# A change to a kernel

A Trainium2 kernel in raw Bass. Each change is traced through the code before it is run; then its result is given, and at the end why.

## The inputs

From the reference program:

~~~python
kernel_name = 'mk_conv_preact_d2_conv_nhwc128_r4_c935c3'
~~~

The reference program's inputs, by name, type and shape:

~~~text
x: float32 [16, 32, 32, 32]
L0_conv_ln_w: float32 [32]
L0_conv_ln_b: float32 [32]
L0_conv_Wq: float32 [32, 128]
L0_conv_Wk: float32 [32, 128]
L0_conv_Wv: float32 [32, 128]
L0_conv_Wg: float32 [32, 128]
L0_conv_bg: float32 [128]
L0_conv_Wo: float32 [128, 32]
L0_conv_bo: float32 [32]
L1_conv_alpha_in: float32 [1]
L1_conv_beta_in: float32 [1]
L1_conv_W_la: float32 [32, 32]
L1_conv_b_la: float32 [32]
L1_conv_W_ga: float32 [32, 32]
L1_conv_b_ga: float32 [32]
L1_conv_W_lb: float32 [32, 32]
L1_conv_b_lb: float32 [32]
L1_conv_W_gb: float32 [32, 32]
L1_conv_b_gb: float32 [32]
L1_conv_alpha_o: float32 [1]
L1_conv_beta_o: float32 [1]
L1_conv_W_go: float32 [32, 32]
L1_conv_b_go: float32 [32]
L1_conv_W_lo: float32 [32, 32]
L1_conv_b_lo: float32 [32]
~~~

## The kernel

This version passes the check below. Parts that the changes do not touch are left out, as marked.

~~~python
import concourse.bass as bass
from concourse import mybir
from contextlib import ExitStack
f32 = mybir.dt.float32
f16 = mybir.dt.float16
bf16 = mybir.dt.bfloat16
ACT = mybir.ActivationFunctionType
ALU = mybir.AluOpType
AX = mybir.AxisListType
N, L, D, H, C = 16, 32, 32, 8, 16
A2, A4 = 4, 8
SB = 4
NS = L // SB
# ... lines 14 to 17 left out
HI, LO = 0, 1
def build(nc, x, ln_w, ln_b, Wq, Wk, Wv, Wg, bg, Wo, bo, al_in, be_in, W_la, b_la, W_ga, b_ga,
          W_lb, b_lb, W_gb, b_gb, al_o, be_o, W_go, b_go, W_lo, b_lo, out):
    ctx = ExitStack()
    with ctx:
# ... lines 23 to 25 left out
        def sem(name):
            s = ctx.enter_context(nc.semaphore(name))
            sem_names[name] = s
            return s
        x_tok = sb("x_tok", [128, A2, L, D])
        xT = sb("xT", [128, NS * COLS])
        zc = sb("zc", [128, 2, A2, SB, D])
        sq = sb("sq", [128, 1024])
        sqx = sb("sqx", [128, COLS])
        zn_tok = sb("zn_tok", [128, 2, A2, D, SB, 2], f16)
        znT = sb("znT", [128, 2, COLS], f16)
        zbd = sb("zbd", [128, A2, 2, COLS], f16)
        Z = sb("Z", [128, 2, A4, A2, D, SB, 2], f16)
# ... lines 39 to 49 left out
        ident = sb("ident", [128, 128])
# ... lines 51 to 53 left out
        allsum = sb("allsum", [128, 2, 128])
# ... lines 55 to 69 left out
        w_bc = sb("w_bc", [128, D])
        b_bc = sb("b_bc", [128, D])
# ... lines 72 to 78 left out
        scrap = sb("scrap", [128, 1])
        minus_half = sb("minus_half", [128, D])
# ... lines 81 to 83 left out
        ln_rs = sb("ln_rs", [128, 2, A2 * SB])
        st1 = sb("st1", [128, 2, NS, N])
        w1_in = sb("w1_in", [128, A2, D])
        w2_in = sb("w2_in", [64, A2, D])
        w12_f = sb("w12_f", [128, 192])
        W1_bd = sb("W1_bd", [128, 2, 2, A2, 2, D], f16)
        Wgo_bd = sb("Wgo_bd", [128, 2, A2, D], f16)
        Wlo_bd = sb("Wlo_bd", [128, A2, D])
        b1_in = sb("b1_in", [128, 2, 2, D])
        b1_r = sb("b1_r", [128, 2, 2, 2, D])
        b1_s = sb("b1_s", [128, 3, 2, 2, D], bf16)
        B1 = sb("B1", [128, 2, A2, 2, D], bf16)
# ... lines 96 to 100 left out
        ksum2 = sb("ksum2", [128, 2])
# ... lines 102 to 111 left out
        bbd = [PP[:, :, :, :].rearrange("p k q m -> p (k q m)").bitcast(f32)
               .rearrange("p (n j c) -> p n j c", n=4, j=L), x_tok[:, :, :, :]]
        gt = [S_sb[:, 4 * k:4 * k + 4].rearrange("p q a n -> p (q a n)")
              .rearrange("p (a m c) -> p a m c", a=A2, m=2) for k in range(3)]
        x1_nfb = xT[:, :].rearrange("p (b f n) -> p b n f", f=A4, n=N)
        k_sb = og[:, :, :].rearrange("p h c -> p (h c)")
        kT = th[:, :, :, :].rearrange("p k h c -> p (k h c)")
        tg = Z[:, :, :, :, :, :, :].rearrange("p r f e d b k -> p (r f e d b k)").bitcast(f32)
        x2 = tg[:, 4096:8192]
        tg = tg[:, 0:4096]
# ... lines 122 to 128 stand in the diff
        PS = [ctx.enter_context(nc.psum_tensor(f"PS{i}", [128, 512], f32)) for i in range(8)]
        bank_tg = lambda i: PS[i % 3]
# ... lines 131 to 136 left out
        wts2_in = sem("wts2_in")
# ... lines 138 to 143 left out
        rsq_k = sem("rsq_k")
        gn_mm = sem("gn_mm")
# ... lines 146 to 158 stand in the diff
        zbd_ld = sem("zbd_ld")
        zT_mm = sem("zT_mm")
# ... lines 161 to 193 left out
        pj_ok = sem("pj_ok")
        bbd_ld = [sem("bbd_ld0"), sem("bbd_ld1")]
# ... lines 196 to 202 stand in the diff
        k_ok = sem("k_ok")
        ks_mm = sem("ks_mm")
        lo_mm = sem("lo_mm")
        lo_s = sem("lo_s")
        lo_g = sem("lo_g")
        x2_ok = [sem("x2_ok0"), sem("x2_ok1")]
# ... lines 209 to 218 stand in the diff
        def bcast(ap, axis, n):
            v = ap.unsqueeze(axis)
            return v.to_broadcast([n if i == axis else s for i, s in enumerate(v.shape)])
        def wait_zn(engine, j):
            if isinstance(j, int) and j == 0:
                engine.wait_ge(ln_0, LZ)
            else:
                engine.wait_ge(ln_z, LZ * j)
# ... lines 227 to 229 left out
        def sp_store(sp, j, par):
            wait_zn(sp, j)
            sp.dma_start(zn_dram.rearrange("n f s e m -> (n f) s (e m)")[:, bass.ds(j, 1)],
                         zn_tok[:, par].rearrange("p e d b k -> p (e d b k)").unsqueeze(1)).then_inc(zn_st[par], 16)
        def sp_period(sp, j, par, half, last=False):
# ... lines 235 to 237 left out
            for e in range(A2):
                rows = slice(D * e, D * e + D)
                sp.dma_start(zbd[rows, e], znT[rows]).then_inc(zbd_ld, 16)
# ... lines 241 to 245 left out
            for copy in range(2):
                for e in range(A2):
                    r0 = 64 * copy + N * e
# ... lines 249 to 252 left out
        def _(sp):
# ... lines 254 to 263 left out
            for r in range(2):
                rows = slice(64 * r, 64 * r + 64)
# ... lines 266 to 274 left out
            for m, b in enumerate((b_ga, b_gb, b_la, b_lb)):
                sp.dma_start(b1_in[0:65:32, m // 2, m % 2], b.partition_broadcast(3)).then_inc(wts2_in, 16)
            for k, b in ((Bgo, b_go), (Blo, b_lo)):
                sp.dma_start(col[:, k:k + 1], b.unsqueeze(0).to_broadcast([A2, D]).unsqueeze(2)).then_inc(wts2_in, 16)
            for k, v in ((Ain, al_in), (Bin, be_in), (Aout, al_o), (Bout, be_o)):
                sp.dma_start(col[:, k:k + 1], v.partition_broadcast(128)).then_inc(wts2_in, 16)
# ... lines 281 to 288 left out
            def bbd_load(g):
# ... lines 290 to 294 left out
                for n in range(4):
                    rows = slice(L * n, L * n + L)
# ... lines 297 to 310 stand in the diff
            bbd_load(2)
            k_move(1)
# ... lines 313 to 315 left out
            for i in range(NS):
                sp.wait_ge(x2_cp[i % 2], i // 2 + 1)
                sp.dma_start(out_dst[:, :, SB * D * i:SB * D * (i + 1)],
                             out_tok[:, :, SB * i:SB * (i + 1)].rearrange("p e b d -> p e (b d)")).then_inc(out_st, 16)
            sp.wait_ge(out_st, 16 * NS)
        def pool_ln_front(pool, j, par):
            z = zc[:, par].rearrange("p e b d -> p e (b d)").rearrange("p e (b d) -> p e b d", d=D)
            if not isinstance(j, int) or j >= 2:
                wait_zn(pool, j - 2)
            nc.gpsimd.tensor_tensor(z, x_tok[:, :, bass.ds(j * SB, SB), :],
                                    bcast(bcast(gn_r[:, :], 1, SB), 1, A2), ALU.mult).then_inc(ln_z, 1)
            pool.wait_ge(ln_z, LZ * (j - 1) + 1)
            zf = zc[:, par].rearrange("p e b d -> p (e b) d")
            nc.gpsimd.tensor_tensor(zf, zf, bcast(gn_sh[:, :], 1, A2 * SB), ALU.add).then_inc(ln_z, 1)
        def pool_ln_back(pool, j, par):
            zf = zc[:, par].rearrange("p e b d -> p (e b) d")
            pool.wait_ge(ln_v, LV * (j + 1))
            nc.gpsimd.tensor_tensor(ln_rs[:, par], ln_ve[:, par], minus_half[:, 0:A2 * SB], ALU.pow).then_inc(ln_z, 1)
            pool.wait_ge(ln_z, LZ * (j - 1) + 3)
            nc.gpsimd.tensor_tensor(zf, zf, bcast(ln_rs[:, par], 2, D), ALU.mult).then_inc(ln_z, 1)
            pool.wait_ge(ln_z, LZ * (j - 1) + 4)
            nc.gpsimd.tensor_tensor(zf, zf, bcast(w_bc[:, :], 1, A2 * SB), ALU.mult).then_inc(ln_z, 1)
# ... lines 338 to 344 stand in the diff
            pool.wait_ge(p_rec, 2 * m + ks[0] // 2 + 1)
            for k in ks:
                P = S_sb[:, 8 * k:8 * k + 8].rearrange("p q a n -> p (q a) n")
                nc.gpsimd.tensor_tensor(P, P, bcast(rden[:, 32 * k:32 * k + 32], 2, N), ALU.mult).then_inc(p_nrm, 1)
        def pool_plo(pool, m, ks):
            for k in ks:
                P = S_sb[:, 8 * k:8 * k + 8].rearrange("p q a n -> p q (a n)")
                pool.wait_ge(p_hi, 4 * m + k + 1)
                nc.gpsimd.tensor_tensor(P2[:, 8 * k:8 * k + 8, LO], P, P2[:, 8 * k:8 * k + 8, HI],
                                        ALU.subtract).then_inc(p_lo, 1)
        def pool_sqx(pool, s):
            pool.wait_ge(x1_ok, s + 1)
# ... lines 357 to 363 stand in the diff
            if stats:
                pool_sqx(pool, j - 3)
            if tail:
                pool_norm(pool, j - 1, (2, 3))
            if LN:
# ... lines 369 to 372 left out
        def z1_norm(engine, ops, g, done):
            for n in range(4 * g, 4 * g + 4):
                ops.tensor_scalar(z1f[g % 2][:, :, n % 4], xT[:, :].rearrange("p (b f n) -> p f b n", f=A4, n=N)[:, :, :, n],
                                  g2[:, 10, n:n + 1], g2[:, 11, n:n + 1], ALU.mult, ALU.add).then_inc(done, 1)
        def z1_low(engine, ops, g, done):
            halves = 2 if g == 0 else 1
            for k in range(halves):
                fs = slice(A4 // halves * k, A4 // halves * (k + 1))
# ... lines 381 to 387 stand in the diff
            zeros(Wgo_bd[:, :, :, :].rearrange("p l e d -> p (l e d)").bitcast(f32))
            zeros(Wlo_bd[:, :, :].rearrange("p e d -> p (e d)"))
# ... lines 390 to 437 stand in the diff
            seq = seqsum[:, :].rearrange("p (n f) -> p n f", f=A4)
            chn = chsum[:, :].rearrange("p (e c) -> p e c", c=D)
            nc.gpsimd.memset(ident[:, :], 0.0).then_inc(zeros_z, 1)
            nc.gpsimd.memset(seqsum[:, :], 1.0 / (L * L)).then_inc(zeros_z, 1)
# ... lines 442 to 444 left out
            nc.gpsimd.affine_select(out=ident[:, :], in_=ident[:, :], compare_op=ALU.not_equal, fill=1.0, base=0,
                                    pattern=[[-1, 128]], channel_multiplier=1).then_inc(zeros_z, 1)
            nc.gpsimd.affine_select(out=seq, in_=seq, compare_op=ALU.is_ge, fill=0.0, base=0,
                                    pattern=[[-A4, N], [0, A4]], channel_multiplier=1).then_inc(zeros_z, 1)
# ... lines 449 to 451 left out
            nc.gpsimd.affine_select(out=seq, in_=seq, compare_op=ALU.is_ge, fill=0.0, base=A4 - 1,
                                    pattern=[[A4, N], [0, A4]], channel_multiplier=-1).then_inc(zeros_z, 1)
            nc.gpsimd.affine_select(out=headmask[:, :], in_=headmask[:, :], compare_op=ALU.is_ge, fill=0.0, base=C - 1,
                                    pattern=[[C, H]], channel_multiplier=-1).then_inc(zeros_z, 1)
            for k in range(A2):
                if k:
                    pool.wait_ge(zeros_z, 10 + k)
                nc.gpsimd.affine_select(out=chn, in_=chn, compare_op=ALU.not_equal, fill=1.0 / (L * L), base=-D * k,
                                        pattern=[[0, A2], [-1, D]], channel_multiplier=1).then_inc(zeros_z, 1)
            nc.gpsimd.tensor_copy(ident16[:, :], ident[:, :]).then_inc(zeros_z, 1)
# ... lines 462 to 470 stand in the diff
                pool_period(pool, j, j % 2, tail=j >= 1, stats=False)
            with pool.Fori(0, LOOPS) as it:
                for i in range(2):
                    pool_period(pool, 2 * it + 3 + i, 1 - i)
            for j in range(NS - 1, NS + 2):
                pool_period(pool, j, j % 2, tail=j <= NS, LN=j < NS - 1)
            nc.gpsimd.memset(bbd[1].rearrange("p n j c -> p (n j c)"), 0.0).then_inc(bbd_z, 1)
            pool.wait_ge(u_mm, 8 * NS)
# ... lines 479 to 487 left out
            pool.wait_ge(k_ok, 5)
            nc.gpsimd.tensor_tensor(col[:, KR:KR + 1], col[:, RV:RV + 1], minus_half[:, 0:1], ALU.pow).then_inc(rsq_k, 1)
            for u in POOL_UNITS:
                pool.wait_ge(lo_g, UNITS.index(u) + 1)
                v = half_n(x2.rearrange("p (b n f) -> p b n f", n=N, f=A4), u)
                nc.gpsimd.tensor_tensor(v, v, half_n(x1_nfb, u), ALU.add).then_inc(x2_ok[0], 1)
# ... lines 494 to 500 stand in the diff
            else:
                act.wait_ge(ln_z, LZ * (j - 1) + 6)
            if not isinstance(j, int) or j >= 2:
                act.wait_ge(zn_st[par], 16 * half)
            nc.scalar.copy(zn_tok[:, par].rearrange("p e d b k -> p e b d k")[:, :, :, :, HI],
                           zc[:, par]).then_inc(ln_a, 1)
        def act_znT(act, j):
            if isinstance(j, int) and j in (1, 2):
# ... lines 509 to 512 left out
            nc.scalar.copy(dst, src).then_inc(zT_ok, 1)
        def j_is_late(j):
            return not isinstance(j, int) or j >= 3
        def act_period(act, j, par, half, tail=True, B=True, A=True, LN=True):
# ... lines 517 to 530 left out
            def t_high(hs):
                for h in hs:
                    act.wait_ge(t_mm, H * j + h + 1)
                    nc.scalar.copy(t_sb[:, HI, :, h], bank_tg(h)[:, :].rearrange("p (q i) -> p q i", i=N)).then_inc(t_hi, 1)
# ... lines 535 to 544 left out
            def PT_copy(k):
                act.wait_ge(pt_mm, 4 * s + k + 1)
                nc.scalar.copy(PT[:, 8 * k:8 * k + 8].rearrange("p q m -> p (q m)"),
# ... lines 548 to 550 left out
            if A and j_is_late(j):
                act_znT(act, j)
# ... lines 553 to 559 stand in the diff
            if A:
                t_high(range(H))
            if LN:
# ... lines 563 to 577 left out
        def _(act):
            act.wait_ge(zeros_z, 1)
            nc.scalar.activation(scrap[:, 0:1], minus_half[:, 0:1], ACT.Sqrt, scale=-1.0)
            for e in range(A2):
# ... lines 582 to 584 left out
                nc.scalar.activation(sq[:, :], x_tok[:, e].rearrange("p b d -> p (b d)"), ACT.Square).then_inc(sq_ok, 1)
                nc.scalar.copy(x_perm[:, :, e], x_tok[:, e]).then_inc(xp_ok, 1)
            def xT_copy(i):
                act.wait_ge(xT_mm, i + 1)
                nc.scalar.copy(xT[:, COLS * i:COLS * i + COLS].rearrange("p (b f n) -> p b f n", f=A4, n=N),
                               PS[2 + i % 2][:, :].rearrange("p (b n f) -> p b f n", f=A4, n=N)).then_inc(xT_ok, 1)
            for i in range(2):
# ... lines 592 to 608 stand in the diff
                              0.25).then_inc(wprep_a, 1)
            for g in range(A2):
                rows = slice(D * g, D * g + D)
                nc.scalar.copy(Wg_bd[rows, HI, :, g], wg_in[rows]).then_inc(wprep_a, 1)
# ... lines 613 to 621 stand in the diff
            with act.Fori(0, LOOPS) as it:
                for i in range(2):
                    act_period(act, 2 * it + 3 + i, 1 - i, it + 1 + i)
            for j in range(NS - 1, NS + 2):
                act_period(act, j, j % 2, j // 2, tail=j <= NS, A=j < NS, LN=j < NS - 1)
            nc.scalar.activation(scrap[:, 0:1], minus_half[:, 0:1], ACT.Sqrt, scale=-1.0)
            act.wait_ge(x1_ok, NS)
            act.wait_ge(x1_st, 2 * (NS - 1))
            nc.scalar.activation(sqx[:, :], xT[:, (NS - 1) * COLS:], ACT.Square).then_inc(x1_sq, 1)
            act.wait_ge(g2_ok, 12)
            nc.scalar.activation(g2[:, 6], g2[:, 5], ACT.Sqrt).then_inc(rsq, 1)
            nc.scalar.activation(scrap[:, 0:1], minus_half[:, 0:1], ACT.Tanh)
            def z1_high(g):
                if g == 0:
                    act.wait_ge(z1_m[0], 4)
                else:
                    act.wait_ge(z1_m[1], 4 * g)
                halves = 2 if g == 0 else 1
                for k in range(halves):
# ... lines 641 to 651 stand in the diff
                        act.wait_ge(pj_ok, 2 * (i - 2))
                    nc.scalar.activation(gt[i % 3].rearrange("p a m c -> p (a m c)"), PS[i % 3][:, 0:256],
                                         ACT.Tanh, scale=0.5).then_inc(pj_th, 1)
            def k_copies(g):
                if g == 0:
                    act.wait_ge(z1_l[1], 2)
# ... lines 658 to 665 stand in the diff
                    nc.scalar.activation(sq[:, 512 * h:512 * h + 512], PS[3 + i % 4][:, :], ACT.Square,
                                         accum_out=ksum[:, 1, i:i + 1]).then_inc(k_sq, 1)
# ... lines 668 to 675 left out
            def out_gates(js):
                for j in js:
                    act.wait_ge(go_mm, j + 1)
                    nc.scalar.activation(tg[:, 512 * j:512 * j + 512], PS[j % 3][:, :], ACT.Tanh,
                                         bias=col[:, BGH:BGH + 1], scale=0.5).then_inc(go_th, 1)
            out_gates(range(0, 4))
            k_copies(3)
# ... lines 683 to 689 stand in the diff
                act.wait_ge(x2_mm, i + 1)
                nc.scalar.copy(out_tok[:, :, SB * i:SB * i + SB].rearrange("p e b d -> p b e d"),
                               PS[1 + i % 3][:, :].rearrange("p (b e d) -> p b e d", b=SB, e=A2)).then_inc(x2_cp[0], 1)
        def dve_ln_centre(dve, j, par):
            z = zc[:, par].rearrange("p e b d -> p (e b) d")
            if isinstance(j, int) and j == 0:
                dve.wait_ge(ln_0, 2)
            else:
                dve.wait_ge(ln_z, LZ * (j - 1) + 2)
            nc.vector.tensor_reduce(ln_mu[:, par], z, op=ALU.add, axis=AX.X).then_inc(ln_v, 1)
            dve.wait_ge(ln_v, LV * j + 1)
# ... lines 701 to 707 stand in the diff
            nc.vector.tensor_scalar(ln_ve[:, par], ln_var[:, par], 1.0 / D, EPS, ALU.mult, ALU.add).then_inc(ln_v, 1)
        def dve_sums(dve, m, ks):
            for k in ks:
                dve.wait_ge(s_exp, 4 * m + k + 1)
                nc.vector.tensor_reduce(sums[:, 32 * k:32 * k + 32], S_sb[:, 8 * k:8 * k + 8]
                                        .rearrange("p q a n -> p (q a) n"), op=ALU.add, axis=AX.X).then_inc(p_sum, 1)
        def dve_stats(dve, s):
            dve.wait_ge(x1_ok, s + 1)
            nc.vector.tensor_reduce(st1[:, 0, bass.ds(s, 1)].rearrange("p s n -> p (s n)"),
                                    xT[:, bass.ds(s * COLS, COLS)].rearrange("p (q n) -> p n q", n=N),
                                    op=ALU.add, axis=AX.X).then_inc(x1_st, 1)
            dve.wait_ge(x1_sq, s + 1)
            nc.vector.tensor_reduce(st1[:, 1, bass.ds(s, 1)].rearrange("p s n -> p (s n)"),
                                    sqx[:, :].rearrange("p (q n) -> p n q", n=N),
                                    op=ALU.add, axis=AX.X).then_inc(x1_st, 1)
# ... lines 723 to 727 left out
        def dve_period(dve, j, par, tail=True, B=True, A=True, LN=True, stats=True):
            s, m = j - 2, j - 1
            for i, k in enumerate((0, 2)):
# ... lines 731 to 733 left out
                                          bank_b(k)[:, :].bitcast(f16)).then_inc(pt_ok[0], 1)
                if tail:
# ... lines 736 to 746 stand in the diff
                                        t_sb[:, HI, :, h], ALU.subtract).then_inc(t_lo, 1)
            for k in range(HP if B else 0):
                dve.wait_ge(o_mm, HP * s + k + 1)
                dve.wait_ge(g_th, HP * s + k + 1)
                nc.vector.scalar_tensor_tensor(out=og[:, k], in0=th[:, par, k], scalar=1.0, in1=bank_b(k)[:, :],
                                               op0=ALU.add, op1=ALU.mult).then_inc(o_ok, 1)
            for k in range(4 if A else 0):
                S = bank_s(k)[:, :].rearrange("p (r n) -> p r n", n=N)
# ... lines 755 to 759 left out
                nc.vector.tensor_tensor(S_sb[:, 8 * k:8 * k + 8].rearrange("p q a n -> p (q a) n"), S,
                                        bcast(nmax[:, k % 2], 2, N), ALU.subtract).then_inc(s_sub, 1)
# ... lines 762 to 765 left out
            if B:
                dve.wait_ge(w_mm, s + 1)
                v = xT[:, bass.ds(s * COLS, COLS)]
# ... lines 769 to 774 stand in the diff
        def _(dve):
            zero(A_bd[:, :, :, :, :].rearrange("p k h e d -> p (k h e d)").bitcast(f32))
            zero(Wg_bd[:, :, :, :, :].rearrange("p k h e c -> p (k h e c)").bitcast(f32))
            zero(Wv_bd[:, :, :, :].rearrange("p h e c -> p (h e c)"))
            zero(b1_in[:, :, :, :].rearrange("p k m d -> p (k m d)")).then_inc(zeros_w, 1)
            for e in range(A2):
                dve.wait_ge(x_in[e], 16)
                nc.vector.tensor_reduce(gn_part[:, 0, :, e], x_tok[:, e].rearrange("p b d -> p d b"), op=ALU.add,
# ... lines 783 to 788 left out
            nc.vector.tensor_reduce(gn_sum[:, :, :], gn_part[:, :, :, :], op=ALU.add, axis=AX.X).then_inc(gn_ok, 1)
# ... lines 790 to 792 left out
            nc.vector.tensor_tensor(gn_tmp[:, 0], gn_mv[:, 0], gn_mv[:, 0], ALU.mult).then_inc(gn_ok, 1)
            dve.wait_ge(gn_ok, 7)
            nc.vector.scalar_tensor_tensor(out=gn_tmp[:, 1], in0=gn_mv[:, 1], scalar=EPS, in1=gn_tmp[:, 0],
                                           op0=ALU.add, op1=ALU.subtract).then_inc(gn_ok, 1)
            dve.wait_ge(gn_ok, 8)
            nc.vector.reciprocal(gn_tmp[:, 2], gn_tmp[:, 1]).then_inc(gn_ok, 1)
            dve.wait_ge(wT_mm, 1)
            nc.vector.tensor_copy(wqT[:, :, :], bcast(PS[4][:, 0:D], 1, A2)).then_inc(wprep, 1)
            nc.vector.tensor_copy(wkT[:, :], PS[4][:, D:2 * D]).then_inc(wprep, 1)
            dve.wait_ge(rsq, 1)
            nc.vector.scalar_tensor_tensor(out=gn_sh[:, :], in0=gn_mv[:, 0], scalar=-1.0, in1=gn_r[:, :],
                                           op0=ALU.mult, op1=ALU.mult).then_inc(gn_ok, 1)
            zf = zc[:, 0].rearrange("p e b d -> p (e b) d")
            nc.vector.tensor_tensor(zc[:, 0], x_tok[:, :, 0:SB, :], bcast(bcast(gn_r[:, :], 1, SB), 1, A2),
                                    ALU.mult).then_inc(ln_0, 1)
            dve.wait_ge(ln_0, 1)
            dve.wait_ge(gn_ok, 10)
            nc.vector.tensor_tensor(zf, zf, bcast(gn_sh[:, :], 1, A2 * SB), ALU.add).then_inc(ln_0, 1)
            dve_ln_centre(dve, 0, 0)
            dve.wait_ge(wprep, 1)
            dve.wait_ge(zeros_z, NZ_MASKS)
# ... lines 814 to 819 stand in the diff
            dve.wait_ge(wts_in, WTS)
# ... lines 821 to 846 stand in the diff
                for i in range(2):
                    dve_period(dve, 2 * it + 3 + i, 1 - i)
            for j in range(NS - 1, NS + 2):
                dve_period(dve, j, j % 2, tail=j <= NS, A=j < NS, LN=j < NS - 1)
            dve_stats(dve, NS - 1)
# ... lines 852 to 854 left out
            dve.wait_ge(x1_st, 2 * NS)
# ... lines 856 to 865 left out
            nc.vector.tensor_scalar(col[:, BGH:BGH + 1], col[:, Bgo:Bgo + 1], 0.5, None, ALU.mult).then_inc(g2_ok, 1)
# ... lines 867 to 879 left out
            for i in range(4 * A4):
                g, f = divmod(i, A4)
# ... lines 882 to 885 left out
                lin = PS[i % 3][:, 256:512].rearrange("p (a m c) -> p a m c", a=A2, m=2)
                for m, dst in ((0, a_buf), (1, b_buf)):
# ... lines 888 to 894 stand in the diff
                dve.wait_ge(k_ok, n)
            dve.wait_ge(k_cp, 8)
            dve.wait_ge(k_sq, 8)
            kstep(1, nc.vector.tensor_reduce(ksum2[:, :], ksum[:, :, :], op=ALU.add, axis=AX.X))
            dve.wait_ge(ks_mm, 1)
            kstep(2, nc.vector.tensor_copy(g2[:, 0, 0:2], PS[7][:, 0:2]))
            kstep(3, nc.vector.tensor_tensor(col[:, T0:T0 + 1], g2[:, 0, 0:1], g2[:, 0, 0:1], ALU.mult))
            kstep(4, nc.vector.tensor_tensor(col[:, V:V + 1], g2[:, 0, 1:2], col[:, T0:T0 + 1], ALU.subtract))
# ... lines 903 to 913 left out
            for i, u in enumerate(UNITS):
                dve.wait_ge(lo_s, i + 1)
                nc.vector.scalar_tensor_tensor(out=unit(x2, u), in0=unit(tg, u), scalar=1.0, in1=unit(x2, u),
                                               op0=ALU.add, op1=ALU.mult).then_inc(lo_g, 1)
# ... lines 918 to 926 left out
        def mm(o, l, r, start=True, stop=True):
            return nc.tensor.matmul(o, l, r, start=start, stop=stop)
# ... lines 929 to 932 left out
        def pe_znT(pe, j, par):
            wait_zn(pe, j)
            if not isinstance(j, int) or j >= 3:
                pe.wait_ge(x1_ok, j - 2)
            zt = bank_w[:, :].bitcast(f16)
            tok = zn_tok[:, par].rearrange("p e d b k -> p (e d) b k")
            for k in (HI, LO):
                for b in range(SB):
                    at = 128 * (SB * k + b)
                    last = nc.tensor.transpose(zt[:, at:at + 128], tok[:, :, b, k], ident16[:, :])
            last.then_inc(zT_mm, 1)
# ... lines 944 to 1041 left out
        def _(pe):
# ... lines 1043 to 1046 left out
            last.then_inc(wT_mm, 1)
            pe.wait_ge(xp_ok, A2)
            for i in range(NS):
                if i >= 2:
                    pe.wait_ge(xT_ok, i - 1)
                for b in range(SB):
                    last = nc.tensor.transpose(PS[2 + i % 2][:, 128 * b:128 * b + 128], x_perm[:, SB * i + b].rearrange("p e d -> p (e d)"), ident[:, :])
                last.then_inc(xT_mm, 1)
                if i == 1:
# ... lines 1056 to 1075 stand in the diff
                for i in range(2):
# ... lines 1077 to 1083 stand in the diff
            mm(PS[1][:, 0:1], allsum[:, 0], col[:, V:V + 1]).then_inc(g2_mm, 1)
            mm(PS[2][:, 0:1], Wlo_bd[:, :, :].rearrange("p e d -> p (e d)"), ones_col[:, :]).then_inc(g2_mm, 1)
            pe.wait_ge(g2_ok, 10)
            def project(g):
                for f in range(A4):
                    i = A4 * g + f
                    if f == 0 or i == A4 // 2:
# ... lines 1091 to 1101 left out
                    mm(o, zz[HI], W[LO], False, True).then_inc(pj_mm, 1)
            def triangle(g):
                pe.wait_ge(bbd_ld[g % 2], 64 * (g // 2 + 1))
                for h in range(2):
# ... lines 1106 to 1108 left out
                    for c in range(16 * h, 16 * h + 16):
                        c8, c4 = divmod(c, 4)
# ... lines 1111 to 1120 left out
            def out_gates(js):
                for j in js:
                    if j < 3:
                        pe.wait_ge(pj_ok, 64)
                    else:
                        pe.wait_ge(go_th, j - 2)
                    split_mm(PS[j % 3][:, :], [Wgo_bd[:, p].rearrange("p e d -> p (e d)") for p in (HI, LO)],
                             [z1[p].rearrange("p f n b -> p b n f")[:, SB * j:SB * j + SB] for p in (HI, LO)]
# ... lines 1129 to 1145 stand in the diff
                    pe.wait_ge(x2_ok[0], 2 + i // 2)
                    pe.wait_ge(x2_ok[1], 2 + i // 2)
                if i >= 3:
                    pe.wait_ge(x2_cp[(i - 3) % 2], (i - 3) // 2 + 1)
                for b in range(SB):
                    at = 128 * (SB * i + b)
                    last = nc.tensor.transpose(PS[1 + i % 3][:, 128 * b:128 * b + 128], x2[:, at:at + 128], ident[:, :])
# ... lines 1153 to 1175 left out
~~~

## The check

Each version is built for the chip and then run in the instruction-level simulator with its race detector on. The run must end, and the outputs must be finite and agree with the reference within bounds. A version can fail by a data race, a semaphore race, a deadlock, NaN or inf, wrong values, a read of memory that it has not written, or a refusal by the build. The simulator fills memory that was never written with NaN and refuses most reads of bytes that still belong to an earlier tile.

## Change 1, to the kernel above

~~~diff
--- before.py
+++ after.py
@@ -122,7 +122,7 @@
         half_n = lambda v, u: v[:, L // 2 * (u % 2):L // 2 * (u % 2) + L // 2, 4 * (u // 2):4 * (u // 2) + 4]
         unit = lambda v, u: half_n(v.rearrange("p (b n f) -> p b n f", n=N, f=A4), u).rearrange("p b n f -> p b (n f)")
         kT_bnf = kT.rearrange("p (f n b) -> p b n f", f=A4, n=N)
-        bank_lo = lambda u: PS[(7, 0, 3, 4, 5, 6, 7, 0)[PE_UNITS.index(u)]]
+        bank_lo = lambda u: PS[(7, 0, 3, 4, 5, 6, 7, 0)[UNITS.index(u)]]
         out_tok = u_sb[:, :, :, :].rearrange("p h q i -> p (h q i)").rearrange("p (a b d) -> p a b d", a=A2, b=L)
         zn_dram = nc.dram_tensor("zn_dram", [N, A4, NS, A2, D * SB * 2], f16, kind="Internal").ap()
         k_dram = nc.dram_tensor("k_dram", [D, A4, A2, N * L], f32, kind="Internal").ap()
@@ -146,13 +146,15 @@
         wT_mm = sem("wT_mm")
         wprep = sem("wprep")
         wprep_a = sem("wprep_a")
-        wprep_p = sem("wprep_p")
+        zeros_w2 = sem("zeros_w2")
+        wprep2 = sem("wprep2")
         xp_ok = sem("xp_ok")
         xT_mm = sem("xT_mm")
         xT_ok = sem("xT_ok")
         ln_0 = sem("ln_0")
         ln_z = sem("ln_z")
         ln_v = sem("ln_v")
+        ln_q = sem("ln_q")
         ln_a = sem("ln_a")
         zn_st = [sem("zn_st0"), sem("zn_st1")]
         Z_ld = [sem("Z_ld0"), sem("Z_ld1")]
@@ -196,7 +198,7 @@
         k_mm = sem("k_mm")
         k_cp = sem("k_cp")
         k_sq = sem("k_sq")
-        k_st = sem("k_st")
+        k_st = [sem("k_st0"), sem("k_st1")]
         kT_ld = [sem(f"kT_ld{g}") for g in range(4)]
         go_mm = sem("go_mm")
         go_th = sem("go_th")
@@ -209,10 +211,9 @@
         x2_mm = sem("x2_mm")
         x2_cp = [sem("x2_cp0"), sem("x2_cp1")]
         out_st = sem("out_st")
-        LZ, LV, LA = 7, 4, 2
+        LZ, LV = 7, 4
         LOOPS = (NS - 4) // 2
-        PE_UNITS = (0, 2, 4, 1, 3, 5, 6, 7)
-        UNITS = (0, 2, 4, 1, 6, 3, 5, 7)
+        UNITS = (0, 2, 4, 1, 3, 5, 6, 7)
         POOL_UNITS = (0, 2, 1, 3)
         NZ_MASKS, NZ_Z = 15, 3
         WTS, WTS2 = 16 * 11, 16 * 16
@@ -297,14 +298,17 @@
                     sp.dma_start(bbd[g % 2][rows, n].rearrange("p j c -> p (j c)"),
                                  b_buf[g % 2][rows].rearrange("p j c -> p (j c)")).then_inc(bbd_ld[g % 2], 16)
             def k_move(g):
-                sp.wait_ge(k_cp, 2 * (g + 1))
-                sp.dma_start(k_dram.rearrange("(c8 c4) f e m -> c4 (f e) c8 m", c4=4)[:, :, :, 128 * g:128 * g + 128]
-                             .rearrange("c4 i c8 m -> (c4 i) c8 m"),
-                             k_sb.rearrange("p (h c m) -> p h c m", h=2, c=8)[:, g % 2]).then_inc(k_st, 16)
-                sp.wait_ge(k_st, 16 * (g + 1))
-                for e in range(A2):
-                    sp.dma_start(kT.rearrange("p (f m) -> p f m", f=A4)[D * e:D * e + D, :, 128 * g:128 * g + 128],
-                                 k_dram[:, :, e, 128 * g:128 * g + 128]).then_inc(kT_ld[g], 16)
+                for h in range(2):
+                    sp.wait_ge(k_cp, 2 * g + h + 1)
+                    sp.dma_start(k_dram.rearrange("(h c8 c4) f e m -> h c4 (f e) c8 m", c4=4, h=2)[h, :, :, :, 128 * g:128 * g + 128]
+                                 .rearrange("c4 i c8 m -> (c4 i) c8 m"),
+                                 k_sb.rearrange("p (s h c m) -> p s h c m", s=2, h=2, c=4)[:, g % 2, h]).then_inc(k_st[h], 16)
+                for h in range(2):
+                    sp.wait_ge(k_st[h], 16 * (g + 1))
+                    for e in range(A2):
+                        r0 = D * e + D // 2 * h
+                        sp.dma_start(kT.rearrange("p (f m) -> p f m", f=A4)[r0:r0 + D // 2, :, 128 * g:128 * g + 128],
+                                     k_dram[D // 2 * h:D // 2 * h + D // 2, :, e, 128 * g:128 * g + 128]).then_inc(kT_ld[g], 16)
             bbd_load(0)
             bbd_load(1)
             k_move(0)
@@ -338,7 +342,7 @@
             pool.wait_ge(ln_z, LZ * (j - 1) + 5)
             nc.gpsimd.tensor_tensor(zf, zf, bcast(b_bc[:, :], 1, A2 * SB), ALU.add).then_inc(ln_z, 1)
         def pool_ln_low(pool, j, par):
-            pool.wait_ge(ln_a, LA * (j + 1))
+            pool.wait_ge(ln_a, j + 1)
             hl = zn_tok[:, par].rearrange("p e d b k -> p e b d k")
             nc.gpsimd.tensor_tensor(hl[:, :, :, :, LO], zc[:, par], hl[:, :, :, :, HI], ALU.subtract).then_inc(ln_z, 1)
         def pool_norm(pool, m, ks):
@@ -357,7 +361,7 @@
             v = xT[:, bass.ds(s * COLS, COLS)]
             nc.gpsimd.tensor_tensor(sqx[:, :], v, v, ALU.mult).then_inc(x1_sq, 1)
         def pool_period(pool, j, par, tail=True, LN=True, stats=True):
-            if LN:
+            if LN and not (isinstance(j, int) and j == 0):
                 pool_ln_front(pool, j + 1, 1 - par)
             if tail:
                 pool_norm(pool, j - 1, (0, 1))
@@ -381,7 +385,7 @@
                 engine.wait_ge(z1_h, g + k + 1 + (g > 0))
                 ops.tensor_tensor(z1[LO][:, fs, 4 * g:4 * g + 4], z1f[g % 2][:, fs], z1[HI][:, fs, 4 * g:4 * g + 4],
                                   ALU.subtract).then_inc(done, 1)
-        def pool_weights2(pool):
+        def pool_clear2():
             zeros = lambda v: nc.gpsimd.memset(v, 0.0)
             zeros(B1[:, :, :, :, :].rearrange("p k e m d -> p (k e m d)").bitcast(f32))
             zeros(W1_bd[:, :, :, :, :, :].rearrange("p l k e m d -> p (l k e m d)").bitcast(f32))
@@ -390,48 +394,7 @@
             nc.gpsimd.memset(ones_bf[:, :], 1.0)
             nc.gpsimd.memset(ones_col[:, :], 1.0)
             nc.gpsimd.memset(allsum[:, 0], 1.0 / (A2 * N * D))
-            nc.gpsimd.memset(allsum[:, 1], 1.0 / (N * L * L * D)).then_inc(wprep_p, 1)
-            pool.wait_ge(wts2_in, WTS2)
-            pool.wait_ge(wprep_p, 1)
-            nc.gpsimd.tensor_scalar(b1_in[:, 1], b1_in[:, 1], 0.5, None, ALU.mult).then_inc(wprep_p, 1)
-            n = 2
-            rest = b1_in[:, :, :, :]
-            for r in range(3):
-                pool.wait_ge(wprep_p, n)
-                nc.gpsimd.tensor_copy(b1_s[:, r], rest).then_inc(wprep_p, 1)
-                n += 1
-                pool.wait_ge(wprep_p, n)
-                if r < 2:
-                    nc.gpsimd.tensor_tensor(b1_r[:, r], rest, b1_s[:, r], ALU.subtract).then_inc(wprep_p, 1)
-                    n += 1
-                    rest = b1_r[:, r]
-            for r in range(3):
-                row = slice(32 * r, 32 * r + 1)
-                nc.gpsimd.tensor_copy(B1[row, :, :, :, :].rearrange("p k e m d -> p k e (m d)"),
-                                      bcast(b1_s[row, r].rearrange("p k m d -> p k (m d)"), 2, A2)).then_inc(wprep_p, 1)
-            n += 3
-            pool.wait_ge(wprep_a, 1)
-            for g in range(A2):
-                rows = slice(D * g, D * g + D)
-                for kind in range(2):
-                    nc.gpsimd.tensor_copy(W1_bd[rows, HI, kind, g].rearrange("p m d -> p (m d)"),
-                                          w12_f[rows, 64 * kind:64 * kind + 64]).then_inc(wprep_p, 1)
-                nc.gpsimd.tensor_copy(Wgo_bd[rows, HI, g], w12_f[rows, 128:160]).then_inc(wprep_p, 1)
-                nc.gpsimd.tensor_copy(Wlo_bd[rows, g], w12_f[rows, 160:192]).then_inc(wprep_p, 1)
-            n += 16
-            pool.wait_ge(wprep_p, n)
-            for g in range(A2):
-                rows = slice(D * g, D * g + D)
-                for kind in range(2):
-                    nc.gpsimd.tensor_tensor(W1_bd[rows, LO, kind, g].rearrange("p m d -> p (m d)"),
-                                            w12_f[rows, 64 * kind:64 * kind + 64],
-                                            W1_bd[rows, HI, kind, g].rearrange("p m d -> p (m d)"),
-                                            ALU.subtract).then_inc(wprep_p, 1)
-                nc.gpsimd.tensor_tensor(Wgo_bd[rows, LO, g], w12_f[rows, 128:160], Wgo_bd[rows, HI, g],
-                                        ALU.subtract).then_inc(wprep_p, 1)
-            assert n + 12 == WPREP2
-            pool.wait_ge(wprep_p, WPREP2)
-        WPREP2 = 1 + 1 + 5 + 3 + 16 + 12
+            nc.gpsimd.memset(allsum[:, 1], 1.0 / (N * L * L * D)).then_inc(zeros_w2, 1)
         @block.gpsimd
         def _(pool):
             nc.gpsimd.memset(minus_half[:, :], -0.5).then_inc(zeros_z, 1)
@@ -462,9 +425,10 @@
             nc.gpsimd.memset(zbd[:, :, :, :].rearrange("p e k c -> p (e k c)").bitcast(f32), 0.0).then_inc(zeros_z, 1)
             for k in range(2):
                 nc.gpsimd.memset(Z[:, k].rearrange("p f e d b k -> p (f e d b k)").bitcast(f32), 0.0).then_inc(zeros_z, 1)
-            pool_weights2(pool)
+            pool_clear2()
             pool.wait_ge(gn_ok, 10)
             pool.wait_ge(wts_in, WTS)
+            pool_ln_front(pool, 1, 1)
             pool.wait_ge(ln_v, LV)
             nc.gpsimd.tensor_tensor(ln_rs[:, 0], ln_ve[:, 0], minus_half[:, 0:A2 * SB], ALU.pow).then_inc(ln_0, 1)
             for j in range(3):
@@ -494,7 +458,7 @@
         def act_ln_square(act, j, par):
             act.wait_ge(ln_v, LV * j + 2)
             nc.scalar.activation(sq[:, 0:512], zc[:, par].rearrange("p e b d -> p (e b d)"),
-                                 ACT.Square).then_inc(ln_a, 1)
+                                 ACT.Square).then_inc(ln_q, 1)
         def act_ln_high(act, j, par, half):
             if isinstance(j, int) and j == 0:
                 act.wait_ge(ln_0, 6)
@@ -553,7 +517,7 @@
             if B:
                 PT_copy(3)
                 u_copies(range(4))
-            if LN:
+            if LN and not (isinstance(j, int) and j == 0):
                 act_ln_square(act, j + 1, 1 - par)
             if B:
                 u_copies(range(4, 8))
@@ -592,17 +556,16 @@
                 xT_copy(i)
             act.wait_ge(gn_ok, 9)
             nc.scalar.activation(gn_r[:, :], gn_tmp[:, 2], ACT.Sqrt).then_inc(rsq, 1)
-            for i in range(2, 4):
+            for i in range(2, 6):
                 xT_copy(i)
-            act.wait_ge(wT_mm, 3)
-            nc.scalar.mul(w12_f[:, 64:128], PS[6][:, 64:128], 0.5)
-            nc.scalar.copy(w12_f[:, 0:64], PS[6][:, 0:64])
-            nc.scalar.copy(w12_f[:, 128:192], PS[6][:, 128:192]).then_inc(wprep_a, 1)
-            for i in range(4, NS):
+            act_ln_square(act, 0, 0)
+            nc.scalar.activation(scrap[:, 0:1], minus_half[:, 0:1], ACT.Tanh)
+            for i in range(6, NS):
                 xT_copy(i)
             act.wait_ge(wts_in, WTS)
             nc.scalar.mul(bg_h[:, :], bg_in[:, :], 0.5).then_inc(wprep_a, 1)
-            act.wait_ge(wT_mm, 4)
+            act_ln_square(act, 1, 1)
+            act.wait_ge(wT_mm, 2)
             for g in range(A2):
                 rows = slice(D * g, D * g + D)
                 nc.scalar.mul(A_bd[rows, HI, :, g], PS[1][rows, 0:256].rearrange("p (h d) -> p h d", h=H),
@@ -613,9 +576,11 @@
             for g in range(A2):
                 rows = slice(D * g, D * g + D)
                 nc.scalar.copy(Wv_bd[rows, :, g], wv_in[rows]).then_inc(wprep_a, 1)
-            act_ln_square(act, 0, 0)
-            nc.scalar.activation(scrap[:, 0:1], minus_half[:, 0:1], ACT.Tanh)
             act_ln_high(act, 0, 0, 0)
+            act.wait_ge(wT_mm, 4)
+            nc.scalar.mul(w12_f[:, 64:128], PS[6][:, 64:128], 0.5)
+            nc.scalar.copy(w12_f[:, 0:64], PS[6][:, 0:64])
+            nc.scalar.copy(w12_f[:, 128:192], PS[6][:, 128:192]).then_inc(wprep_a, 1)
             act_znT(act, 0)
             for j in range(3):
                 act_period(act, j, j % 2, j // 2, tail=j >= 1, B=j >= 2)
@@ -641,11 +606,10 @@
                     fs = slice(A4 // halves * k, A4 // halves * (k + 1))
                     nc.scalar.copy(z1[HI][:, fs, 4 * g:4 * g + 4], z1f[g % 2][:, fs]).then_inc(z1_h, 1)
             z1_high(0)
-            z1_high(1)
             def gates(g):
                 for f in range(A4):
-                    if g == 0 and f in (3, 7):
-                        z1_high(2 + f // 4)
+                    if A4 * g + f in (2, 6, 10):
+                        z1_high((A4 * g + f) // 4 + 1)
                     i = A4 * g + f
                     act.wait_ge(pj_mm, i + 1)
                     if i >= 3:
@@ -658,8 +622,8 @@
                 for h in range(2):
                     i = 2 * g + h
                     act.wait_ge(k_mm, i + 1)
-                    if h == 0 and g >= 2:
-                        act.wait_ge(k_st, 16 * (g - 1))
+                    if g >= 2:
+                        act.wait_ge(k_st[h], 16 * (g - 1))
                     dst = k_sb.rearrange("p (s c m) -> p s c m", s=2, c=8)[:, g % 2, 4 * h:4 * h + 4]
                     nc.scalar.activation(dst.rearrange("p c m -> p (c m)"), PS[3 + i % 4][:, :], ACT.Identity,
                                          accum_out=ksum[:, 0, i:i + 1]).then_inc(k_cp, 1)
@@ -683,7 +647,7 @@
             out_gates(range(4, 8))
             act.wait_ge(k_ok, 12)
             for u in UNITS:
-                act.wait_ge(lo_mm, PE_UNITS.index(u) + 1)
+                act.wait_ge(lo_mm, UNITS.index(u) + 1)
                 nc.scalar.activation(unit(x2, u), bank_lo(u)[:, :].rearrange("p (b m) -> p b m", m=32),
                                      ACT.Identity, bias=col[:, CV:CV + 1], scale=col[:, KS:KS + 1]).then_inc(lo_s, 1)
             for i in range(0, NS, 2):
@@ -701,7 +665,7 @@
             nc.vector.scalar_tensor_tensor(out=z, in0=bcast(ln_mu[:, par], 2, D), scalar=-1.0 / D, in1=z,
                                            op0=ALU.mult, op1=ALU.add).then_inc(ln_v, 1)
         def dve_ln_rstd(dve, j, par):
-            dve.wait_ge(ln_a, LA * j + 1)
+            dve.wait_ge(ln_q, j + 1)
             nc.vector.tensor_reduce(ln_var[:, par], sq[:, 0:512].rearrange("p (t d) -> p t d", d=D), op=ALU.add,
                                     axis=AX.X).then_inc(ln_v, 1)
             dve.wait_ge(ln_v, LV * j + 3)
@@ -736,11 +700,15 @@
                     dve_sums(dve, m, (2 + i,))
             if tail:
                 dve_reciprocal(dve, m, 1)
-            if LN:
+            if LN and not (isinstance(j, int) and j == 0):
                 dve_ln_centre(dve, j + 1, 1 - par)
                 dve_ln_rstd(dve, j + 1, 1 - par)
             if stats:
                 dve_stats(dve, s - 1)
+            if isinstance(j, int) and j == NS:
+                dve_weights2(dve)
+            if isinstance(j, int) and j == NS + 1:
+                dve_biases2(dve)
             for h in range(H if A else 0):
                 dve.wait_ge(t_hi, H * j + h + 1)
                 nc.vector.tensor_tensor(t_sb[:, LO, :, h], bank_tg(h)[:, :].rearrange("p (q i) -> p q i", i=N),
@@ -769,6 +737,46 @@
                 nc.vector.scalar_tensor_tensor(out=v, in0=bank_w[:, :], scalar=bo_col[:, 0:1], in1=v,
                                                op0=ALU.add, op1=ALU.add).then_inc(x1_ok, 1)
         WP1 = 3 + 3 + 4 + 4
+        WPREP2 = 16 + 12 + 1 + 5 + 3
+        def dve_weights2(dve):
+            dve.wait_ge(zeros_w2, 1)
+            dve.wait_ge(wprep_a, 14)
+            for g in range(A2):
+                rows = slice(D * g, D * g + D)
+                for kind in range(2):
+                    nc.vector.tensor_copy(W1_bd[rows, HI, kind, g].rearrange("p m d -> p (m d)"),
+                                          w12_f[rows, 64 * kind:64 * kind + 64]).then_inc(wprep2, 1)
+                nc.vector.tensor_copy(Wgo_bd[rows, HI, g], w12_f[rows, 128:160]).then_inc(wprep2, 1)
+                nc.vector.tensor_copy(Wlo_bd[rows, g], w12_f[rows, 160:192]).then_inc(wprep2, 1)
+            dve.wait_ge(wprep2, 16)
+            for g in range(A2):
+                rows = slice(D * g, D * g + D)
+                for kind in range(2):
+                    nc.vector.tensor_tensor(W1_bd[rows, LO, kind, g].rearrange("p m d -> p (m d)"),
+                                            w12_f[rows, 64 * kind:64 * kind + 64],
+                                            W1_bd[rows, HI, kind, g].rearrange("p m d -> p (m d)"),
+                                            ALU.subtract).then_inc(wprep2, 1)
+                nc.vector.tensor_tensor(Wgo_bd[rows, LO, g], w12_f[rows, 128:160], Wgo_bd[rows, HI, g],
+                                        ALU.subtract).then_inc(wprep2, 1)
+        def dve_biases2(dve):
+            dve.wait_ge(wts2_in, WTS2)
+            nc.vector.tensor_scalar(b1_in[:, 1], b1_in[:, 1], 0.5, None, ALU.mult).then_inc(wprep2, 1)
+            n = 16 + 12 + 1
+            rest = b1_in[:, :, :, :]
+            for r in range(3):
+                dve.wait_ge(wprep2, n)
+                nc.vector.tensor_copy(b1_s[:, r], rest).then_inc(wprep2, 1)
+                n += 1
+                dve.wait_ge(wprep2, n)
+                if r < 2:
+                    nc.vector.tensor_tensor(b1_r[:, r], rest, b1_s[:, r], ALU.subtract).then_inc(wprep2, 1)
+                    n += 1
+                    rest = b1_r[:, r]
+            for r in range(3):
+                row = slice(32 * r, 32 * r + 1)
+                nc.vector.tensor_copy(B1[row, :, :, :, :].rearrange("p k e m d -> p k e (m d)"),
+                                      bcast(b1_s[row, r].rearrange("p k m d -> p k (m d)"), 2, A2)).then_inc(wprep2, 1)
+            assert n + 3 == WPREP2
         def zero(v):
             return nc.vector.memset(v, 0.0)
         @block.vector
@@ -814,6 +822,7 @@
             nc.vector.tensor_tensor(wqTm, bcast(wqT[:, :, :].rearrange("p e d -> p (e d)"), 1, H),
                                     bcast(headmask[:, :], 2, 128), ALU.mult).then_inc(wprep, 1)
             dve_ln_rstd(dve, 0, 0)
+            dve_ln_centre(dve, 1, 1)
             nc.vector.tensor_tensor(a2mask[:, :], headmask[:, 0:A2], headmask[:, A2:H], ALU.add).then_inc(wprep, 1)
             dve.wait_ge(wprep, 4)
             nc.vector.tensor_scalar(a2mask[:, :], a2mask[:, :], 0.5, None, ALU.mult).then_inc(wprep, 1)
@@ -821,26 +830,27 @@
             dve.wait_ge(wprep, 5)
             nc.vector.tensor_tensor(Wo_h[:, :, :, :], bcast(wo_in[:, :, :], 2, A2),
                                     bcast(bcast(a2mask[:, :], 2, D), 1, HP), ALU.mult).then_inc(wprep, 1)
-            dve.wait_ge(wprep_a, 6)
+            dve_ln_rstd(dve, 1, 1)
+            dve.wait_ge(ln_0, 3)
+            for n, by in ((4, bcast(ln_rs[:, 0], 2, D)), (5, bcast(w_bc[:, :], 1, A2 * SB))):
+                nc.vector.tensor_tensor(zf, zf, by, ALU.mult).then_inc(ln_0, 1)
+                dve.wait_ge(ln_0, n)
+            nc.vector.tensor_tensor(zf, zf, bcast(b_bc[:, :], 1, A2 * SB), ALU.add).then_inc(ln_0, 1)
+            dve.wait_ge(wprep_a, 5)
             for g in range(A2):
                 rows = slice(D * g, D * g + D)
                 nc.vector.scalar_tensor_tensor(out=A_bd[rows, LO, :, g], in0=PS[1][rows, 0:256]
                                                .rearrange("p (h d) -> p h d", h=H), scalar=0.25,
                                                in1=A_bd[rows, HI, :, g], op0=ALU.mult,
                                                op1=ALU.subtract).then_inc(wprep, 1)
-            dve.wait_ge(wprep_a, 10)
+            dve.wait_ge(ln_a, 1)
+            hl = zn_tok[:, 0].rearrange("p e d b k -> p e b d k")
+            nc.vector.tensor_tensor(hl[:, :, :, :, LO], zc[:, 0], hl[:, :, :, :, HI], ALU.subtract).then_inc(ln_0, 1)
+            dve.wait_ge(wprep_a, 9)
             for g in range(A2):
                 rows = slice(D * g, D * g + D)
                 nc.vector.tensor_tensor(Wg_bd[rows, LO, :, g], wg_in[rows], Wg_bd[rows, HI, :, g],
                                         ALU.subtract).then_inc(wprep, 1)
-            dve.wait_ge(ln_0, 3)
-            for n, by in ((4, bcast(ln_rs[:, 0], 2, D)), (5, bcast(w_bc[:, :], 1, A2 * SB))):
-                nc.vector.tensor_tensor(zf, zf, by, ALU.mult).then_inc(ln_0, 1)
-                dve.wait_ge(ln_0, n)
-            nc.vector.tensor_tensor(zf, zf, bcast(b_bc[:, :], 1, A2 * SB), ALU.add).then_inc(ln_0, 1)
-            dve.wait_ge(ln_a, LA)
-            hl = zn_tok[:, 0].rearrange("p e d b k -> p e b d k")
-            nc.vector.tensor_tensor(hl[:, :, :, :, LO], zc[:, 0], hl[:, :, :, :, HI], ALU.subtract).then_inc(ln_0, 1)
             for j in range(3):
                 dve_period(dve, j, j % 2, tail=j >= 1, B=j >= 2, stats=False)
             with dve.Fori(0, LOOPS) as it:
@@ -888,7 +898,7 @@
                     nc.vector.scalar_tensor_tensor(out=dst[g % 2][:, A2 * f:A2 * f + A2], in0=gt[i % 3][:, :, m],
                                                    scalar=1.0, in1=lin[:, :, m], op0=ALU.add,
                                                    op1=ALU.mult).then_inc(pj_ok, 1)
-                if i == 0:
+                if i == 2:
                     z1_low(dve, nc.vector, 1, z1_l[0])
             def kstep(n, ins):
                 ins.then_inc(k_ok, 1)
@@ -1056,20 +1066,19 @@
                     pe.wait_ge(gn_ok, 5)
                     mm(PS[0][:, 0:2 * D], seqsum[:, :], gn_sum[:, :, :].rearrange("p k d -> p (k d)")
                        ).then_inc(gn_mm, 1)
-                if i == 3:
-                    pe.wait_ge(wts2_in, WTS2)
-                    nc.tensor.transpose(PS[6][:, 0:128], w1_in[:, :, :].rearrange("p g d -> p (g d)"),
-                                        ident[:, :]).then_inc(wT_mm, 1)
-                    nc.tensor.transpose(PS[6][:, 128:192], w2_in[:, :, :].rearrange("p g d -> p (g d)"),
-                                        ident[0:64, 0:64]).then_inc(wT_mm, 1)
             pe.wait_ge(wprep, 3)
             for h in range(H):
                 last = mm(PS[1][:, D * h:D * h + D], wqTm[:, h], wkT[:, :])
             last.then_inc(wT_mm, 1)
+            pe.wait_ge(wts2_in, WTS2)
+            nc.tensor.transpose(PS[6][:, 0:128], w1_in[:, :, :].rearrange("p g d -> p (g d)"),
+                                ident[:, :]).then_inc(wT_mm, 1)
+            nc.tensor.transpose(PS[6][:, 128:192], w2_in[:, :, :].rearrange("p g d -> p (g d)"),
+                                ident[0:64, 0:64]).then_inc(wT_mm, 1)
             pe.wait_ge(xT_ok, NS)
+            pe_znT(pe, 0, 0)
             pe.wait_ge(wprep, WP1)
-            pe.wait_ge(wprep_a, 14)
-            pe_znT(pe, 0, 0)
+            pe.wait_ge(wprep_a, 13)
             for j in range(3):
                 pe_period(pe, j, j % 2, 0, B=j == 2)
             with pe.Fori(0, LOOPS) as it:
@@ -1077,7 +1086,7 @@
                     pe_period(pe, 2 * it + 3 + i, 1 - i, it + i)
             for j in range(NS - 1, NS + 2):
                 pe_period(pe, j, j % 2, j // 2 - 1, A=j < NS)
-            pe.wait_ge(wprep_p, WPREP2)
+            pe.wait_ge(wprep2, WPREP2)
             pe.wait_ge(g2_ok, 1)
             mm(PS[0][:, 0:2 * N], chsum[:, :], g2[:, 0:2].rearrange("p k n -> p (k n)")).then_inc(g2_mm, 1)
             pe.wait_ge(g2_ok, 8)
@@ -1129,17 +1138,18 @@
                              ).then_inc(go_mm, 1)
             out_gates(range(0, 4))
             triangle(3)
-            out_gates(range(4, 8))
+            out_gates(range(4, 7))
+            pe.wait_ge(k_ok, 1)
+            mm(PS[7][:, 0:2], allsum[:, 1], ksum2[:, :]).then_inc(ks_mm, 1)
+            out_gates((7,))
             def lo(u):
                 mm(bank_lo(u)[:, :], Wlo_bd[:, :, :].rearrange("p e d -> p (e d)"), half_n(kT_bnf, u)).then_inc(lo_mm, 1)
-            pe.wait_ge(k_ok, 1)
-            mm(PS[7][:, 0:2], allsum[:, 1], ksum2[:, :]).then_inc(ks_mm, 1)
             for u, engine_sem, n in ((0, k_ok, 2),
                                      (2, go_th, 8),
                                      (4, k_sq, 8), (1, k_sq, 8), (3, k_sq, 8), (5, k_sq, 8),
                                      (6, lo_s, 1), (7, lo_s, 2)):
                 pe.wait_ge(engine_sem, n)
-                pe.wait_ge(kT_ld[u // 2], 64)
+                pe.wait_ge(kT_ld[u // 2], 128)
                 lo(u)
             for i in range(NS):
                 if i % 4 == 0:
~~~

### Trace

1. Hunks in order.
- `bank_lo` indexes `UNITS`.
- Semaphores: `wprep_p` goes; `zeros_w2`, `wprep2`, `ln_q` and a pair `k_st[0..1]` come.
- `LA` goes and `PE_UNITS` goes. `UNITS` changes from (0,2,4,1,6,3,5,7) to (0,2,4,1,3,5,6,7).
- `k_move` is split in halves h.
- `pool_ln_low` waits `ln_a` j+1. `pool_period` skips the front at j=0.
- `pool_weights2` shrinks to `pool_clear2`. `pool_ln_front(pool, 1, 1)` is hoisted.
- ACT: squares increment `ln_q`, two squares are hoisted, the w12 copies move late, and the `z1_high` and `k_st` waits change.
- DVE: `dve_weights2` at j=8, `dve_biases2` at j=9, prologue reordered, `z1_low(1)` at i=2.
- PE: w12 transposes move after the A matmuls, `pe_znT` is earlier, `wprep_a` 13, `ks_mm` before `out_gates((7,))`, `kT_ld` 128.

2. Counts of `wprep_a`, with A2=4, A4=8. ACT gives bg_h 1, A_bd to 5, Wg_bd to 9, Wv_bd to 13, w12_f to 14. DVE waits 5 before the A_bd LO ops, 9 before Wg LO and 14 in `dve_weights2`. PE waits 13. Each number covers its data.

3. `wT_mm`: 1, then A matmuls 2, then transposes 3 and 4. ACT waits 2 before reading PS[1] and 4 before PS[6]. Does the DVE zeroing of A_bd precede ACT's write? `wT_mm` 2 follows PE's `wprep` 3, which DVE gives after its memsets. Covered.

4. PE no longer waits for the w12 read of PS[6] (13, not 14). Could a period matmul overwrite it? ACT issues the w12 copies before `act_znT(act, 0)`, whose copy gives `zT_ok`; ACT is strict FIFO. The PE period lines and the `bank_w` definition are left out, so whether every PS[6] write follows a `zT_ok` wait, and whether `bank_w` avoids PS[6] and PS[1], cannot be read here. No fault is shown.

5. LN prologue. `ln_v`: centre(0) 1,2; rstd(0) 3,4; centre(1) 5,6; rstd(1) 7,8. DVE order is exactly that. ACT square(0) waits 2 and gives `ln_q` 1. Square(1) waits `ln_v` 6, so DVE's read of `sq` for j=0 (`ln_v` 3) is finished before `sq` is overwritten. `ln_z`: pool front(1) gives 1,2 and centre(1) waits 2. Back(1) waits `ln_v` 8. `ln_a` is now given only by `act_ln_high`: high(0) gives 1, high(1) gives 2, and `pool_ln_low` waits j+1. The balance holds.

6. Deadlock in the prologue? Pool front(1) needs `gn_ok` 10 and `wts_in`, both independent of it. DVE rstd(0) needs ACT past `xT_copy(5)`, which needs only PE's transposes. DVE rstd(1) needs ACT past `xT_copy(7)` and bg_h. Then `ln_0`: pool pow gives 3, DVE 4,5,6, ACT high(0) waits 6 after Wg/Wv, DVE waits `ln_a` 1 and gives 7, and PE `pe_znT` waits 7. PE's `wts2_in` needs only SP loads and, ahead of some of them, DVE's `zeros_w`, given first. The `wT_mm` 4 that ACT waits for comes before PE's `pe_znT` wait. No cycle.

7. Weights: HI 4*(2+1+1)=16, LO 4*3=12, reaching 28. The bias scale gives 29. The rounds give copy 30, sub 31, copy 32, sub 33, copy 34; the rows give 37. `WPREP2` is 16+12+1+5+3=37 and the assert holds with n=34. DVE waits `zeros_w2` 1 before writing the memset buffers, and PE waits `wprep2` 37, so `ones_bf` and `allsum` follow transitively. DVE input pairs have equal start partitions. The final loop runs j=7,8,9, so both helpers run once.

8. `k_move`: ACT copy i=2g+h gives `k_cp` 2g+h+1, the wait used. The source [128,4,128] is slot g%2, half h, matching ACT's `4 * h:4 * h + 4`. The DRAM view has c4 step 32*512 over 32 steps of 512, so it merges. Loads place 16 rows at D*e+16h. `kT_ld[g]` gets 2*4*16=128, as waited. For g=2, ACT waits `k_st[h]` 16; for g=3, 32: the stores of g-2. Each semaphore has one store in flight. Good.

9. `z1_high`: 0 first, then 1, 2, 3 at i=2, 6, 10. `z1_low(1)` waits `z1_h` 3 (2 from g=0, 1 from g=1), which ACT gives before gate 2, while DVE reaches it after consuming gate 2. High(3) needs pool's norm 3, which needs `z1_l[0]` and, through `z1_low` of g=2 ahead of it, `z1_h` 4 from high(2); both are given by then. No cycle.

10. `ks_mm`: out_gates 4..6 wait `go_th` 2,3,4, given by ACT's first four. `k_ok` 1 needs `k_cp` and `k_sq` 8 from `k_copies(3)`, before ACT's second gate group. PS[7] is not among 0..2 or 3..6. Fine.

11. `bank_lo`: 0→7, 2→0, 4→3, 1→4, 3→5, 5→6, 6→7, 7→0. Unit 6 waits `lo_s` 1 (unit 0 read) and unit 7 waits `lo_s` 2 (unit 2 read). ACT and PE orders coincide. Fine.

12. What does the new `UNITS` order do to counted waits downstream? `half_n` takes tokens 16*(u%2).. and n 4*(u//2)... PE's first output transposes (i=0..3, tokens 0..15) read all n, hence units 0,2,4,6. PE waits at i=0 `x2_ok[0]` 2 and `x2_ok[1]` 2. Pool gives units 0,2 first through `POOL_UNITS` (0,2,1,3). The remaining units 4,5,6,7 belong to DVE.

13. In the old `UNITS` the non-pool units appear as 4,6,5,7, so two increments of `x2_ok[1]` mean 4 and 6. In the new one they appear as 4,5,6,7, so two mean 4 and 5. The residual add of unit 6 would then be unordered with the PE transposes at i=0..3, which read its columns of `x2`. At i=4 the wait is 4 and everything is complete. The DVE adds lie in lines 918 to 926, left out: a fixed order (4,6,5,7) there would keep this safe, a walk of `UNITS` would not. The printed DVE loop beside them is `for i, u in enumerate(UNITS):`.

14. Does another wait close it? PE's `x2_cp` waits start at i=3 and concern output copies. PE's own `lo_s` waits reach only 2. Nothing printed orders unit 6's add before transpose 0; even its `lo_g` step is not waited for by PE.

15. Weighing: counts, banks and `k_move` balance. The outstanding risk is the count 2 on `x2_ok[1]`, whose meaning followed the old placement of 6 before 5. The hidden add loop probably follows `UNITS`. The forecast is a data race on `x2` between DVE's unit 6 add and PE's first output transposes, with a pass possible if the hidden order is fixed.

Verdict before the run: it fails with a data race (chance of passing: 45 in 100).

### Result

The version failed with a data race.

~~~text
RaceCondition: Single-core race (core 0)
WRITE(Z) without proper synchronization with prior op READ(Z) which is PE instruction #2322, but this WRITE is only synchronized with PE instructions through #2320.
Prior Instruction I-4738 :  PE Matmult wait:S[x2_ok1]>=2 out=[dt.float32@PS1_set:[[512, 128], [1, 128]]] in=[dt.float32@ident_set:[[128, 128], [1, 128]], dt.float32@Z_set+4096:[[8192, 128], [1, 128]]] start_tensor_calc=True stop_tensor_calc=True is_transpose=True tile_size=(128, 128) tile_position=(0, 0) 
Current Instruction I-1485 : ACT Activation wait:S[lo_mm]>=7 out=[dt.float32@Z_set+4192:[[8192, 128], [128, 16], [1, 32]]] in=[dt.float32@PS7_set:[[512, 128], [1, 512]], dt.float32@col_set+12:[[16, 128], [1, 1]], dt.float32@col_set+10:[[16, 128], [1, 1]], 0] func=ActivationFunctionType.Identity  update:S[lo_s]++1
~~~

## Trying a fix

Step 13 found this fault. The PE transpose with `wait:S[x2_ok1]>=2` reads `x2` from `Z_set+4096`. The ACT write at `Z_set+4192` (96 = 12*8), after `lo_mm` 7, is unit 6. The wait must count units 4, 5 and 6, which keeps the new `UNITS`.

~~~diff
--- before.py
+++ after.py
@@ -1155,5 +1155,5 @@
                 if i % 4 == 0:
                     pe.wait_ge(x2_ok[0], 2 + i // 2)
-                    pe.wait_ge(x2_ok[1], 2 + i // 2)
+                    pe.wait_ge(x2_ok[1], 3 + i // 4)
                 if i >= 3:
                     pe.wait_ge(x2_cp[(i - 3) % 2], (i - 3) // 2 + 1)
~~~

The patched wait asks 3 at i=0 and 4 at i=4. If the left-out adds follow `UNITS`, as the failure makes likely, 3 covers units 4, 5 and 6, so the early transposes have all of 0, 2, 4 and 6. The total stays 4, and PE has issued every `lo` matmul by then, so no cycle arises. The remaining risk is a second fault in the output stage or in left-out lines that this race hid. Chance of passing: 88 in 100.

The patched version passed the check.

The run confirms that a count of 3 at i = 0 orders unit 6 before the first transposes; the patched version was not run on a chip. The patch cures the fault. It gives up an overlap: those transposes also wait for unit 5, which they do not read. Placing 6 before 5 in `UNITS` again, with `PE_UNITS` back for `bank_lo` and ACT's `lo_mm` wait and the count 2 at i = 0, would avoid that but take back a part of the change. The forecast rested on the left-out adds following `UNITS`, and said so.

## Why change 1 failed

The rule that decides the case is in the code: where one engine's compute instructions raise a semaphore, a counted wait covers, of those increments, only the first ones in issue order. Before the change, the old `UNITS` placed unit 6 ahead of unit 5, and that order alone made the unchanged count at i = 0 sufficient. A chip can be harmed too (not run): the transpose could read unit 6 before its activation, gate or residual add, and the output would be wrong.

The trace in hindsight. The forecast was right, and step 13 decided it. Step 15 expected the clash with "DVE's unit 6 add"; the message reports the earlier ACT write of the same unit against the same PE transpose, so the missing order is the one found. Step 13 rested on the left-out add loop, and the result settles that doubt: the count 2 does not cover unit 6. Step 4 rested on left-out PE lines and step 9 on left-out norm lines. The patched version, which differs only in the wait on `x2_ok[1]`, passed, which supports both in the simulator.

To carry over. When a change reorders a list of work units, recompute every wait that counts increments made in that order: list which units the first n increments now stand for, and compare them with the units that the waiting instruction reads.
